# A change to a kernel

A Trainium2 kernel in raw Bass. Each change is traced through the code before it is run; then its result is given, and at the end why.

## The inputs

The reference program's inputs, by name, type and shape:

~~~text
x: float32 [32, 256, 256]
adj: float32 [256, 256]
L0_gnn_weight: float32 [256, 256]
L0_gnn_bias: float32 [256]
L0_ffn_weight: float32 [256, 256]
L1_gnn_Wq: float32 [256, 256]
L1_gnn_Wk: float32 [256, 256]
L1_gnn_Wv: float32 [256, 256]
L1_ffn_W: float32 [7, 160, 160]
L1_ffn_b: float32 [7, 160]
~~~

## The kernel

This version passes the check below. Parts that the changes do not touch are left out, as marked.

~~~python
from contextlib import ExitStack
import concourse.bass as bass
from concourse import mybir
from concourse.alu_op_type import AluOpType as ALU
ACT = mybir.ActivationFunctionType
AX = mybir.AxisListType
F32 = mybir.dt.float32
BF16 = mybir.dt.bfloat16
I32 = mybir.dt.int32
F32R = mybir.dt.float32r
PARTS = ("high", "low")
PRODUCTS = ((0, 0), (0, 1), (1, 0))
P = 128
EPS = 1e-5
FP8_MAX = 448.0
AMAX_FLOOR = 1e-12
MAGIC_SHIFT = float(1 << 20)
# ... lines 18 to 29 left out
def mlp_columns(layers, ge):
# ... lines 31 to 34 left out
    at, start = {}, 0
    for name, width in widths.items():
        at[name] = slice(start, start + width)
        start += width
    return at, start
def adj_ffn_kernel(nc, x, adj, adj_turned, gnn_w, gnn_b, ffn_w, wq, wk, wv_turned, mlp, layers, ge, out):
    B, N, D = x.shape
    LAYERS, GE = layers, ge
    NT = N // P
    DT = D // P
    TILES = B * NT
    UB = 2
    UT = UB * NT
    UNITS = B // UB
    UW = UT * D
    BW = NT * D
    REM = GE - P
# ... lines 52 to 56 left out
    SENT = 2
    HALF = SLOTS // 2
# ... lines 59 to 64 left out
    with ExitStack() as ctx:
        def sb(name, shape, dt=F32):
            return ctx.enter_context(nc.sbuf_tensor(name, shape, dt))
        def sem(name):
            return ctx.enter_context(nc.semaphore(name))
        AHEAD = 3
        PIECES = 4
        x_all = sb("x_all", [P, TILES, D])
        xn_all = sb("xn_all", [P, TILES, D])
# ... lines 74 to 80 stand in the diff
        ffn_w_sb = sb("ffn_w_sb", [P, DT, D])
        ffn_wq = sb("ffn_wq", [P, DT, D], BF16)
        qk_w = [sb(f"qk_w_{part}", [P, DT, D], F32R) for part in PARTS]
        wv_t = [sb(f"wv_t_{part}", [P, DT, D], F32R) for part in PARTS]
        at, mlp_width = mlp_columns(LAYERS, GE)
        mlp_sb = sb("mlp_sb", [P, mlp_width])
        w_sq = mlp_sb[:, at["sq"]].rearrange("p (l e) -> p l e", l=HID)
        w_mm, w_rr, w_mr = w_sq[:, :, 0:P], w_sq[:, :, P:2 * P], w_sq[:, :, 2 * P:2 * P + REM]
        w_rm = mlp_sb[:, at["rm"]].rearrange("p (l c e) -> p l c e", l=HID, c=CHUNKS)
        w_in = mlp_sb[:, at["in"]]
        w_in_m = w_in[:, 0:N_POS_USED * P].rearrange("p (a e) -> p a e", a=N_POS_USED)
        w_in_r = w_in[:, N_POS_USED * P:].rearrange("p (a e) -> p a e", a=N_POS_USED)
        w6_m, w6_r = mlp_sb[:, at["out_m"]], mlp_sb[:, at["out_r"]]
        b_main, b_rem, b_out = mlp_sb[:, at["b_main"]], mlp_sb[:, at["b_rem"]], mlp_sb[:, at["b_out"]]
        iota_p = sb("iota_p", [P, P])
        iota_slot = iota_p[:, 0:TILES]
        before = sb("before", [P, P])
# ... lines 98 to 100 left out
        buf_w = sb("buf_w", [P, UW])
        buf_m = sb("buf_m", [P, UW])
        buf_t = sb("buf_t", [P, UW])
        buf_n = sb("buf_n", [P, UW])
# ... lines 105 to 109 left out
        q_rows = sb("q_rows", [P, UT, D], BF16)
        q_t = sb("q_t", [P, UB, DT, N], BF16)
# ... lines 112 to 116 left out
        shift = sb("shift", [P, 4, UT])
        std = sb("std", [P, 4, UT])
        rstd = sb("rstd", [P, 4, UT])
        amax_u = sb("amax_u", [P, UNITS])
        amax_p = sb("amax_p", [P, 2])
        amax = sb("amax", [P, 2])
        fscale = sb("fscale", [P, 2])
        fscale_up = sb("fscale_up", [P, 1])
        finv = sb("finv", [P, 2])
        fout = sb("fout", [P, 1])
        most = sb("most", [P, 1])
        most_i = sb("most_i", [P, 1], I32)
        total_i = sb("total_i", [1, 1], I32)
        found = sb("found", [P, N_POS_USED, SLOTS])
# ... lines 131 to 136 stand in the diff
        y_t = [b[:].rearrange("p (b e n) -> p b e n", b=UB, e=DT) for b in (buf_m, buf_t)]
        wq_sb, wk_sb = (buf_r[:, i * DT * D:(i + 1) * DT * D].rearrange("p (e d) -> p e d", e=DT) for i in (0, 1))
        wv_raw = q_t[:].rearrange("p b e n -> p (b e n)").bitcast(F32)
        xn_b = tiles(buf_n)
        rel_32 = buf_r[:].rearrange("p (b m n) -> p b m n", b=UB, m=NT)
        rel_sq = buf_w[:].rearrange("p (b m n) -> p b m n", b=UB, m=NT)
        hit = adj_t[:, 0, :].rearrange("p (t i) -> p t i", t=UT)
# ... lines 144 to 146 left out
        mask = free[:, 0:2 * TILES].rearrange("p (a t) -> p a t", a=2)
        pos, slot_of, back_sum, result = (free[:, i * TILES:(i + 1) * TILES] for i in (2, 3, 4, 5))
# ... lines 149 to 184 left out
        def unit(buf, k):
            return buf[:, bass.ds(UT * k, UT), :] if not isinstance(k, int) else buf[:, UT * k:UT * (k + 1), :]
        def block_of(rows, j):
            return rows[:, :, bass.ds(SLOTS * j, SLOTS)] if not isinstance(j, int) else rows[:, :, SLOTS * j:SLOTS * (j + 1)]
        def half(buf, k, b):
            t = UT * k + NT * b
            return buf[:, bass.ds(t, NT), :] if not isinstance(k, int) else buf[:, t:t + NT, :]
        def column(buf, k):
            return buf[:, bass.ds(k, 1)] if not isinstance(k, int) else buf[:, k:k + 1]
        def after(k, first=0):
            return k >= first if isinstance(k, int) else True
        x_loaded = [sem("x_loaded_even"), sem("x_loaded_odd")]
        adj_loaded, gnn_loaded, ffn_loaded = sem("adj_loaded"), sem("gnn_loaded"), sem("ffn_loaded")
# ... lines 198 to 205 stand in the diff
        ln_rstd = [sem(f"ln{i}_rstd") for i in range(4)]
        ln_rows = [sem(f"ln{i}_rows") for i in range(4)]
# ... lines 208 to 215 stand in the diff
        q_turned, q_t_ready, ffn_done, x2_added = sem("q_turned"), sem("q_t_ready"), sem("ffn_done"), sem("x2_added")
        xt_turned, xt_moved, qk_done, qk_moved = sem("xt_turned"), sem("xt_moved"), sem("qk_done"), sem("qk_moved")
# ... lines 218 to 221 left out
        sq_ready, ss_done, norm_ready, inv_ready = sem("sq_ready"), sem("ss_done"), sem("norm_ready"), sem("inv_ready")
        att_done, x3_added = sem("att_done"), sem("x3_added")
# ... lines 224 to 230 stand in the diff
        parcels_sent, parcels_in, all_arrived = sem("parcels_sent"), sem("parcels_in"), sem("all_arrived")
        part_turned, part_moved, unpack_step = sem("part_turned"), sem("part_moved"), sem("unpack_step")
# ... lines 233 to 243 left out
        clip_step, all_back, final_step, final_ready = sem("clip_step"), sem("all_back"), sem("final_step"), sem("final_ready")
        def rows_of(w):
# ... lines 246 to 257 stand in the diff
        @block.sync
        def _(sp):
            for par in range(2):
                sp.dma_start(unit(x_all, par), unit(x_rows, par)).then_inc(x_loaded[par], 16)
            sp.dma_start(wv_raw.rearrange("p (e d) -> p e d", e=DT), rows_of(wv_turned)).then_inc(wv_loaded, 16)
# ... lines 263 to 271 left out
            def store(k):
# ... lines 273 to 280 left out
                sp.dma_start(unit(out_rows, k)[:, :, OUTPUT_COL + OUTPUT_W:D],
                             unit(x_all, k)[:, :, OUTPUT_COL + OUTPUT_W:D]).then_inc(base_right, 16)
# ... lines 283 to 290 left out
            sp.wait_ge(base_left, 16 * UNITS)
            sp.wait_ge(base_right, 16 * UNITS)
# ... lines 293 to 306 stand in the diff
            pool.tensor_copy(ident_bf[:], ident[:]).then_inc(consts_ready, 1)
            pool.iota(iota_p[:], [[1, P]], base=1, channel_multiplier=0, allow_small_or_imprecise_dtypes=True)
# ... lines 309 to 312 left out
            pool.iota(iota_up[:], [[1, NIB]], base=1, channel_multiplier=0,
                      allow_small_or_imprecise_dtypes=True).then_inc(consts_ready, 1)
            pool.wait_ge(gnn_loaded, 32)
            def add_bias(k):
                pool.wait_ge(ln_rows[0], k + 1)
# ... lines 318 to 329 stand in the diff
                else:
                    pool.wait_ge(exponent_ready, k)
                pool.tensor_tensor(tiles(buf_w), unit(xn_all, k),
                                   fscale_up[:].unsqueeze(1).to_broadcast([P, UT, D]), ALU.mult).then_inc(scaled_ready, 1)
            def at_least_normal(k):
                pool.wait_ge(exponent_ready, k + 1)
                stand_alone(pool, "pool")
                pool.tensor_scalar(buf_m[:], buf_m[:], LEAST_MAGIC, None, ALU.max).then_inc(magic_ready, 1)
            def rounded(k):
                pool.wait_ge(summed_ready, k + 1)
                if after(k, 1):
                    pool.wait_ge(q_turned, k)
                pool.tensor_tensor(q_rows[:].rearrange("p t d -> p (t d)"), buf_t[:], buf_m[:],
                                   ALU.subtract).then_inc(q_ready, 1)
            def add_rows(k):
                pool.wait_ge(ln_rows[3], k + 1)
                pool.tensor_tensor(unit(x_all, k), unit(x_all, k), unit(xn_all, k), ALU.add).then_inc(base_ready, 1)
            def low_relations(k):
                for b in range(UB):
# ... lines 349 to 351 left out
                    pool.tensor_tensor(rel_t[1][:, b], rel_32[:, b], rel_t[0][:, b].bitcast(F32),
                                       ALU.subtract).then_inc(rel_low, 1)
            at_least_normal(AHEAD - 1)
            rounded(AHEAD - 1)
            def phase_b(k, final=None):
                more = final is None or final + AHEAD < UNITS
                if more:
                    scale_up(k + AHEAD)
# ... lines 360 to 369 left out
                phase_b(k)
            for k in range(UNITS - AHEAD, UNITS):
# ... lines 372 to 379 stand in the diff
            pool.memset(f_rows, 0.0).then_inc(zeroed, 1)
        @block.scalar
        def _(act):
# ... lines 383 to 385 left out
            def root(n, k, src=None):
                act.wait_ge(ln_moments[n], k + 1)
                act.activation(std[:, n], mv[:, :, 1], ACT.Sqrt, bias=eps[:, 0:1]).then_inc(ln_std[n], 1)
            def spread(n, k):
                act.wait_ge(ln_moments[n], k + 1)
                stand_alone(act, "act")
                for i in range(UT):
                    ins = act.activation(xn_all[:, UT * k + i, :], x_all[:, UT * k + i, :], ACT.Square,
                                         bias=nmean[:, i:i + 1], accum_out=squares[:, i:i + 1])
                ins.then_inc(ln_squares[n], 1)
                act.wait_ge(ln_squares[n], k + 1)
                act.activation(std[:, n], squares[:], ACT.Sqrt, scale=1.0 / D, bias=eps[:, 0:1]).then_inc(ln_std[n], 1)
            def scale_rows(n, k):
                act.wait_ge(ln_shift[n], k + 1)
                stand_alone(act, "act")
                for i in range(UT):
                    ins = act.activation(xn_all[:, UT * k + i, :], x_all[:, UT * k + i, :], ACT.Identity,
                                         scale=rstd[:, n, i:i + 1], bias=shift[:, n, i:i + 1])
                ins.then_inc(ln_rows[n], 1)
            act.wait_ge(consts_ready, 1)
            root(0, 0)
            def move_y(k, par, b):
                act.wait_ge(y_done, UB * k + b + 1)
                act.copy(y_t[par][:, b].rearrange("p e n -> p (e n)"), psum[:, Y[b], :]).then_inc(y_moved, 1)
# ... lines 410 to 430 left out
            act.copy(wv_t[0][:].rearrange("p e d -> p (e d)"), wv_raw).then_inc(weights_high, 1)
# ... lines 432 to 434 left out
                phase_a(2 * j + 2, 0)
            for k in range(UNITS - 3, UNITS):
# ... lines 437 to 445 stand in the diff
                act.wait_ge(ln_shift[2], k)
                stand_alone(act, "act")
                for i in range(UT):
                    ins = act.activation(xn_b[:, i, :], x_all[:, UT * k + i, :], ACT.Identity,
                                         scale=rstd[:, 2, i:i + 1], bias=shift[:, 2, i:i + 1])
                ins.then_inc(ln_rows[2], 1)
            def move_q(k):
                act.wait_ge(q_turned, k + 1)
                act.copy(q_t[:].rearrange("p b e n -> p (b e n)"), psum[:, QT, :].bitcast(BF16)).then_inc(q_t_ready, 1)
            def move_xt(k):
                for b in range(UB):
                    act.wait_ge(xt_turned, UB * k + b + 1)
                    act.copy(xn_t[0][:, :, b, :], psum[:, XT[b], :].rearrange("p (e n) -> p e n", e=DT)).then_inc(xt_moved, 1)
            def move_qk(k, e):
                act.wait_ge(qk_done, DT * k + e + 1)
                act.copy(qk_t[0][:, e].rearrange("p b n -> p (b n)"), psum[:, QK[e], :]).then_inc(qk_moved, 1)
            def move_v(k, b):
                act.wait_ge(v_done, UB * k + b + 1)
                act.copy(v_sb[0][:, b].rearrange("p m d -> p (m d)"), psum[:, VB[b], :]).then_inc(v_moved, 1)
            def high_relations(k):
                for b in range(UB):
                    act.wait_ge(rel_masked, UB * k + b + 1)
                    act.copy(rel_t[0][:, b], rel_32[:, b]).then_inc(rel_high, 1)
            def square_relations(k, scaled_later):
                if scaled_later:
                    act.wait_ge(exponent_ready, k + AHEAD + 1)
                for b in range(UB):
                    act.activation(rel_sq[:, b], rel_32[:, b], ACT.Square).then_inc(sq_ready, 1)
# ... lines 474 to 483 stand in the diff
            move_q(1)
            def phase_b(k, final=None):
                nxt = final is None or final + 1 < UNITS
                nxt2 = final is None or final + 2 < UNITS
# ... lines 488 to 494 left out
                if nxt2:
                    move_q(k + 2)
# ... lines 497 to 518 left out
            def high_layer(l):
                act.copy(mm_parts[l % 2][0], w_mm[:, l, :])
                act.copy(rm_parts[l % 2][0], w_rm[:, l]).then_inc(layer_high, 1)
            def mlp_block(j):
# ... lines 523 to 525 left out
                for h in range(2):
                    act.wait_ge(f_turned, 2 * j + h + 1)
                    act.copy(f_t[:, h, :], psum[:, FT[h], :]).then_inc(f_t_ready, 1)
# ... lines 529 to 554 left out
            for h in range(2):
# ... lines 556 to 561 left out
                act.activation(part, part, ACT.Relu, scale=-1.0, bias=ones[:, 0:1]).then_inc(part_onehots, 1)
            move_part(0, 0)
            mlp_block(0)
            act.wait_ge(total_int, 1)
# ... lines 566 to 570 left out
            act.wait_ge(most_int, 1)
# ... lines 572 to 577 left out
        def _(pe):
            pe.wait_ge(adj_loaded, 16)
            pe.wait_ge(gnn_loaded, 32)
            def y_part(k, par):
                pe.wait_ge(ln_rows[0], k + 1)
                for b in range(UB):
                    if after(k, 1):
                        pe.wait_ge(y_moved, UB * (k - 1) + b + 1)
                    for e in range(DT):
                        for m in range(NT):
                            mm = pe.matmul(psum[:, Y[b], e * N:(e + 1) * N],
                                           xn_a[par][:, b * NT + m, e * P:(e + 1) * P], adj_t[:, m, :],
                                           start=m == 0, stop=m == NT - 1)
                    mm.then_inc(y_done, 1)
            def gnn_part(k, par):
                for b in range(UB):
# ... lines 594 to 596 left out
                    for h in range(NT):
                        for e in range(DT):
                            mm = pe.matmul(psum[:, G[b], h * D:(h + 1) * D],
# ... lines 600 to 607 stand in the diff
                    y_part(2 * j + par, par)
                    gnn_part(2 * j + par - 1, 1 - par)
            gnn_part(UNITS - 1, 1)
            pe.wait_ge(att_loaded, 48)
            for i in range(DT):
                for e in range(DT):
# ... lines 614 to 633 stand in the diff
                        pe.wait_ge(xt_low, b + 1)
                    for h in range(NT):
                        for e in range(DT):
                            mm = pe.matmul(psum[:, FFN[b], h * D:(h + 1) * D], q_t[:, b, e, h * P:(h + 1) * P],
                                           ffn_wq[:, e, :], start=e == 0, stop=e == DT - 1)
                    mm.then_inc(ffn_done, 1)
            def turn_x(k, ffn_ahead=1):
                pe.wait_ge(ln_rows[2], k + 1)
                pe.wait_ge(x2_added, UB * (k + ffn_ahead + 1))
                for b in range(UB):
                    for e in range(DT):
                        for m in range(NT):
                            at = (e * NT + m) * P
                            mm = pe.transpose(psum[:, XT[b], at:at + P], xn_b[:, b * NT + m, e * P:(e + 1) * P], ident[:])
                    mm.then_inc(xt_turned, 1)
            def qk(k):
# ... lines 650 to 652 left out
                for o in range(DT):
# ... lines 654 to 656 left out
                    for i, (e, w, x) in enumerate(steps):
                        mm = pe.matmul(psum[:, QK[o], :], qk_w[w][:, e, o * P:(o + 1) * P],
                                       xn_t[x][:, e].rearrange("p b n -> p (b n)"), start=i == 0, stop=i == len(steps) - 1)
                    mm.then_inc(qk_done, 1)
            def values(k, b):
                if after(k, 1):
                    pe.wait_ge(x3_added, UB * (k - 1) + b + 1)
                for m in range(NT):
                    steps = [(e, x, w) for x, w in PRODUCTS for e in range(DT)]
                    for i, (e, x, w) in enumerate(steps):
                        mm = pe.matmul(psum[:, VB[b], m * D:(m + 1) * D], xn_t[x][:, e, b, m * P:(m + 1) * P],
                                       wv_t[w][:, e, :], start=i == 0, stop=i == len(steps) - 1)
                mm.then_inc(v_done, 1)
            def relations(k):
                pe.wait_ge(qk_moved, DT * (k + 1))
                pe.wait_ge(qk_low, DT * (k + 1))
                for b in range(UB):
                    for m in range(NT):
                        steps = [(e, x, q) for x, q in PRODUCTS for e in range(DT)]
                        for i, (e, x, q) in enumerate(steps):
                            mm = pe.matmul(psum[:, REL[b], m * N:(m + 1) * N], xn_t[x][:, e, b, m * P:(m + 1) * P],
                                           qk_t[q][:, e, b, :], start=i == 0, stop=i == len(steps) - 1)
                    mm.then_inc(rel_done, 1)
            def attend(k):
                for b in range(UB):
                    pe.wait_ge(rel_high, UB * k + b + 1)
                    pe.wait_ge(v_low, UB * k + b + 1)
                    for h in range(NT):
                        steps = [(m, r, v) for r, v in PRODUCTS for m in range(NT)]
                        for i, (m, r, v) in enumerate(steps):
                            if h == 0 and r == 1 and m == 0:
                                pe.wait_ge(rel_low, UB * k + b + 1)
                            mm = pe.matmul(psum[:, ATT[b], h * D:(h + 1) * D], rel_t[r][:, b, m, h * P:(h + 1) * P],
                                           v_sb[v][:, b, m, :], start=i == 0, stop=i == len(steps) - 1)
                    mm.then_inc(att_done, 1)
            def sum_squares(k):
# ... lines 693 to 695 left out
                for b in range(UB):
                    for h in range(NT):
                        for m in range(NT):
                            mm = pe.matmul(psum[:, SS, b * NT + h:b * NT + h + 1], rel_sq[:, b, m, h * P:(h + 1) * P],
# ... lines 700 to 731 left out
            def mlp_block(j):
                pe.wait_ge(f_ready, j + 1)
                for h in range(2):
                    for s in range(HALF):
                        mm = pe.transpose(psum[:, FT[h], s * P:(s + 1) * P], f_rows[:, h * HALF + s, :], ident[:])
                    mm.then_inc(f_turned, 1)
                for c in range(CHUNKS):
# ... lines 739 to 742 left out
                    if c == CHUNKS // 2:
                        for r in range(CHUNKS):
                            mm = pe.matmul(psum[REM * r:REM * (r + 1), RB, :], w_in_r[:, r % 2, :], f_t[:, r // 2, :],
                                           start=True, stop=True)
                        mm.then_inc(rem_done, 1)
                for l in range(1, HID + 1):
# ... lines 749 to 776 left out
                    for c in range(CHUNKS):
                        for i, (w, x) in enumerate(PRODUCTS):
                            mm = pe.matmul(psum[:, MAIN[c], :], rm_parts[(l - 1) % 2][w][:, c, :],
                                           hid_r_parts[(l - 1) % 2][x], start=False, stop=i == len(PRODUCTS) - 1)
                        mm.then_inc(main_done[c], 1)
# ... lines 782 to 789 left out
                for s in range(HALF):
                    mm = pe.transpose(psum[:, FT[0], s * P:(s + 1) * P], last_sb[:, s * P:(s + 1) * P], ident[:])
                mm.then_inc(last_turned, 1)
# ... lines 793 to 799 stand in the diff
                    pe.wait_ge(parcels_in, g)
                for i in range(GROUP):
                    if i % (GROUP // 2) == 0:
                        pe.wait_ge(parcels_ready, 2 * g + i // (GROUP // 2) + 1)
                    mm = pe.matmul(psum[:, ARRIVE, 0:SENT * TILES], to_part[:, i, :],
                                   parcels[:, i].rearrange("p f t -> p (f t)"), start=i == 0, stop=i == GROUP - 1)
                mm.then_inc(parcels_sent, 1)
            def turn_part(g):
# ... lines 808 to 811 left out
                for i in range(GROUP):
                    if not after(g, 1) and i % (GROUP // 2) == 0:
                        pe.wait_ge(part_onehots, 1 + i // (GROUP // 2))
                    mm = pe.transpose(psum[:, TURN[i // per], i % per * P:(i % per + 1) * P], to_part[:, i, :], ident[:])
                mm.then_inc(part_turned, 1)
            def send_back(g, which):
# ... lines 818 to 821 left out
                for i in range(GROUP):
                    mm = pe.matmul(psum[:, BACK[i // per], i % per * TILES:(i % per + 1) * TILES],
                                   to_part_t[which][:, i, :], results, start=True, stop=True)
                mm.then_inc(sent_back, 1)
            turn_part(0)
            send(0)
            pe.wait_ge(most_int, 1)
# ... lines 829 to 835 left out
            pe.wait_ge(total_int, 1)
# ... lines 837 to 849 left out
        def _(dve):
# ... lines 851 to 874 left out
            def mean(n, k):
                dve.tensor_scalar(nmean[:], sums[:], -1.0 / D, None, ALU.mult).then_inc(ln_moments[n], 1)
            def scale_and_shift(n, k):
# ... lines 878 to 882 left out
                if n == 2:
                    dve.scalar_tensor_tensor(out=shift[:, n], in0=mv[:, :, 0], scalar=-1.0, in1=rstd[:, n],
                                             op0=ALU.mult, op1=ALU.mult).then_inc(ln_shift[n], 1)
                else:
                    dve.tensor_tensor(shift[:, n], nmean[:], rstd[:, n], ALU.mult).then_inc(ln_shift[n], 1)
            def low(dst, src, high, s=None):
                ins = dve.tensor_tensor(dst, src, high.bitcast(F32), ALU.subtract)
                if s is not None:
                    ins.then_inc(s, 1)
            def exponents(m, w):
                return dve.tensor_scalar(m.bitcast(I32), w.bitcast(I32), EXPONENT_BITS, HALF_BIT,
                                         ALU.bitwise_and, ALU.bitwise_or)
# ... lines 895 to 904 stand in the diff
                dve.wait_ge(wq_step, 2)
                dve.tensor_scalar(fscale[:, 1:2], finv[:, 1:2], FP8_MAX, None, ALU.mult).then_inc(wq_step, 1)
            def weight_exponents():
                dve.wait_ge(wq_step, 3)
                dve.tensor_scalar(wa, w_flat, fscale[:, 1:2], MAGIC_SHIFT, ALU.mult, ALU.mult).then_inc(wq_step, 1)
                dve.wait_ge(wq_step, 4)
                exponents(wb, wa).then_inc(wq_step, 1)
            def weight_rounded():
                dve.wait_ge(wq_step, 5)
                at_least(wb).then_inc(wq_step, 1)
                dve.wait_ge(wq_step, 6)
                dve.scalar_tensor_tensor(out=wa, in0=w_flat, scalar=fscale[:, 1:2], in1=wb,
                                         op0=ALU.mult, op1=ALU.add).then_inc(wq_step, 1)
                dve.wait_ge(wq_step, 7)
                dve.tensor_tensor(ffn_wq[:].rearrange("p e d -> p (e d)"), wa, wb, ALU.subtract).then_inc(ffn_wq_ready, 1)
# ... lines 920 to 937 left out
            def see_amax(k):
                dve.wait_ge(ln_rows[1], k + 1)
                dve.tensor_reduce(column(amax_u, k), unit(xn_all, k).rearrange("p t d -> p (t d)"), AX.X, ALU.max,
                                  apply_absolute_value=True).then_inc(amax_seen, 1)
            def phase_a(k, par, j3, final=None):
                nxt3 = final is None or final + 3 < UNITS
                add_gnn(k)
                if final == UNITS - 1:
                    moments(1, k, nth=0)
                    see_amax(k - 1)
                    normalise(1, k, lambda i: xn_all[:, UT * k + i, :])
                    return
                mean(1, k)
                if nxt3:
# ... lines 952 to 957 stand in the diff
            for k in range(3):
                first_norm(k, k % 2, k // 2)
                first_rows(k, k % 2)
                if k == 1:
# ... lines 962 to 967 stand in the diff
            with dve.Fori(0, UNITS // 2 - 2) as j:
                phase_a(2 * j + 1, 1, j + 2)
                phase_a(2 * j + 2, 0, j + 2)
            for k in range(UNITS - 3, UNITS):
                phase_a(k, k % 2, 0, final=k)
# ... lines 973 to 990 stand in the diff
                if after(k, 1):
                    dve.wait_ge(q_ready, k)
                exponents(buf_m[:], buf_w[:]).then_inc(exponent_ready, 1)
            def add_magic(k):
                dve.wait_ge(magic_ready, k + 1)
# ... lines 996 to 1002 stand in the diff
                at_least(buf_m[:]).then_inc(magic_ready, 1)
            def first_rounded(k):
                add_magic(k)
                dve.wait_ge(summed_ready, k + 1)
# ... lines 1007 to 1015 stand in the diff
                    dve.wait_ge(ffn_done, UB * k + b + 1)
                    dve.scalar_tensor_tensor(out=half(x_all, k, b), in0=psum[:, FFN[b], :].rearrange("p (h d) -> p h d", h=NT),
                                             scalar=fout[:, 0:1], in1=half(x_all, k, b),
                                             op0=ALU.mult, op1=ALU.add).then_inc(x2_added, 1)
                dve.wait_ge(x2_added, UB * (k + 1))
            def mask_relations(k, b):
# ... lines 1022 to 1025 left out
                dve.tensor_tensor(rel_32[:, b], psum[:, REL[b], :].rearrange("p (m n) -> p m n", m=NT), adj_nat[:],
                                  ALU.mult).then_inc(rel_masked, 1)
# ... lines 1028 to 1040 left out
            def hits(k):
# ... lines 1042 to 1044 left out
                dve.scalar_tensor_tensor(
                    out=hit, in0=unit(xn_all, k)[:, :, NIBBLES_COL:NIBBLES_COL + NIBBLES * NIB], scalar=0.5,
                    in1=iota_down[:].unsqueeze(1).to_broadcast([P, UT, NIBBLES * NIB]),
                    op0=ALU.is_gt, op1=ALU.mult).then_inc(hits_ready, 1)
            def first_hits(k):
                dve.wait_ge(hits_ready, k + 1)
                dve.tensor_reduce(unit(code, k), hit.rearrange("p t (g i) -> p t g i", g=NIBBLES),
                                  AX.X, ALU.max).then_inc(codes_ready, 1)
# ... lines 1053 to 1058 left out
            def low_xt(k):
                for b in range(UB):
                    dve.wait_ge(xt_moved, UB * k + b + 1)
                    low(xn_t[1][:, :, b, :], psum[:, XT[b], :].rearrange("p (e n) -> p e n", e=DT), xn_t[0][:, :, b, :], xt_low)
            def low_qk(k, e):
                dve.wait_ge(qk_moved, DT * k + e + 1)
                low(qk_t[1][:, e].rearrange("p b n -> p (b n)"), psum[:, QK[e], :],
                    qk_t[0][:, e].rearrange("p b n -> p (b n)"), qk_low)
            def low_v(k, b):
# ... lines 1068 to 1074 stand in the diff
            dve.wait_ge(weights_high, 2)
            low(qk_w[1][:].rearrange("p e d -> p (e d)"), psum[:, PREP, :], qk_w[0][:].rearrange("p e d -> p (e d)"), weights_low)
            first_rounded(1)
# ... lines 1078 to 1083 left out
            def phase_b(k, final=None):
                nxt = final is None or final + 1 < UNITS
                nxt2 = final is None or final + 2 < UNITS
                more = final is None or final + AHEAD < UNITS
# ... lines 1088 to 1119 left out
            for k in range(UNITS - AHEAD, UNITS):
                phase_b(k, final=k)
            add_att(UNITS - 1)
            moments(3, UNITS - 1, nth=0)
            nibbles(UNITS - 2)
            normalise(3, UNITS - 1, lambda i: xn_all[:, UT * (UNITS - 1) + i, :])
            nibbles(UNITS - 1)
            def xn_col(c):
                return xn_all[:, :, c]
            dve.tensor_scalar(mask[:, 0], xn_col(MUL_COL), 0.5, None, ALU.is_ge).then_inc(mask_step, 1)
            dve.wait_ge(mask_step, 1)
# ... lines 1131 to 1137 stand in the diff
            by_tile = feats[:, 0:NIBBLES, :].rearrange("p f t -> p t f")
            dve.tensor_scalar(by_tile, code, -1.0, float(NIB), ALU.mult, ALU.add).then_inc(feats_step, 1)
            dve.wait_ge(feats_step, 1)
            dve.scalar_tensor_tensor(out=by_tile, in0=code, scalar=0.0, in1=by_tile,
                                     op0=ALU.is_gt, op1=ALU.mult).then_inc(feats_step, 1)
            dve.tensor_copy(sent_of[:, 1, :], xn_col(OPCODE_COL)).then_inc(feats_step, 1)
            dve.wait_ge(feats_step, 2)
            dve.tensor_tensor(by_tile, by_tile, places[:].unsqueeze(1).to_broadcast([P, TILES, NIBBLES]),
                              ALU.mult).then_inc(feats_step, 1)
            dve.wait_ge(feats_step, 4)
            dve.tensor_reduce(sent_of[:, 0, :], by_tile, AX.X, ALU.add).then_inc(feats_step, 1)
            dve.wait_ge(sums_done, 1)
            dve.tensor_copy(total_i[:], psum[0:1, COUNTS, 1:2]).then_inc(total_int, 1)
            dve.tensor_copy(packed[:, 0:1], psum[:, COUNTS, 0:1]).then_inc(place_step, 1)
            dve.tensor_scalar(used, iota_slot, pos[:, TILES - 1:TILES], None, ALU.is_le).then_inc(place_step, 1)
            dve.wait_ge(place_step, 1)
            dve.tensor_scalar(place_i[:, 0], iota_slot, packed[:, 0:1], -1.0, ALU.add, ALU.add).then_inc(place_step, 1)
# ... lines 1155 to 1160 left out
            dve.tensor_scalar(place, place_i, 1.0, None, ALU.add).then_inc(place_step, 1)
            dve.wait_ge(place_step, 6)
            dve.tensor_tensor(place[:, 0], place[:, 0], used, ALU.mult).then_inc(place_step, 1)
# ... lines 1164 to 1171 left out
            def send(g, which):
# ... lines 1173 to 1179 left out
                dve.tensor_tensor(parcels, sel[which].unsqueeze(2).to_broadcast([P, GROUP, SENT, TILES]),
                                  sent_of.unsqueeze(1).to_broadcast([P, GROUP, SENT, TILES]), ALU.mult).then_inc(pick_step, 1)
                dve.wait_ge(pick_step, 3 * g + 2)
                dve.tensor_reduce(sent, parcels, AX.X, ALU.add).then_inc(pick_step, 1)
# ... lines 1184 to 1189 left out
                for h in range(2):
                    some = slice(h * GROUP // 2, (h + 1) * GROUP // 2)
                    shape = [P, GROUP // 2, SENT, TILES]
                    dve.tensor_tensor(parcels[:, some], to_tile[which][:, some].unsqueeze(2).to_broadcast(shape),
                                      sent[:, some].unsqueeze(3).to_broadcast(shape), ALU.mult).then_inc(parcels_ready, 1)
            def take_in(g):
                dve.wait_ge(parcels_sent, g + 1)
                came = psum[:, ARRIVE, 0:SENT * TILES].rearrange("p (f t) -> p f t", f=SENT)
                if after(g, 1):
                    dve.wait_ge(parcels_in, g)
                    dve.tensor_tensor(arrived, came, arrived, ALU.add).then_inc(parcels_in, 1)
                else:
                    dve.tensor_copy(arrived, came).then_inc(parcels_in, 1)
            def low_layer(l, nth):
                dve.wait_ge(layer_high, nth)
# ... lines 1205 to 1212 stand in the diff
            dve.wait_ge(most_int, 1)
            longest = dve.value_load(most_i[0:1, 0:1])
# ... lines 1215 to 1232 left out
            def mlp_block(j):
# ... lines 1234 to 1239 left out
                for l in range(RELUS):
# ... lines 1241 to 1247 left out
                    for c in range(1, CHUNKS, 2):
                        dve.wait_ge(main_done[c], RELUS * j + l + 1)
                        dve.tensor_scalar(hid[c], psum[:, MAIN[c], :], b_main[:, l:l + 1], 0.0,
                                          ALU.add, ALU.max).then_inc(hid_ready[c], 1)
# ... lines 1252 to 1331 left out
def lay_out_mlp(w, b):
# ... lines 1333 to 1336 left out
    at, width = mlp_columns(layers, ge)
# ... lines 1338 to 1340 left out
    turned = w.transpose(2, 0, 1)[:, 1:1 + hid]
# ... lines 1342 to 1379 left out
~~~

## The check

Each version is built for the chip and then run in the instruction-level simulator with its race detector on. The run must end, and the outputs must be finite and agree with the reference within bounds. A version can fail by a data race, a semaphore race, a deadlock, NaN or inf, wrong values, a read of memory that it has not written, or a refusal by the build. The simulator fills memory that was never written with NaN and refuses most reads of bytes that still belong to an earlier tile.

## Change 1, to the kernel above

~~~diff
--- before.py
+++ after.py
@@ -74,7 +74,7 @@
         ident = sb("ident", [P, P])
         ident_bf = sb("ident_bf", [P, P], BF16)
         eps = sb("eps", [P, 1])
-        ones = sb("ones", [P, TILES])
+        ones = sb("ones", [P, P])
         adj_nat = sb("adj_nat", [P, NT, N])
         adj_t = sb("adj_t", [P, NT, N])
         gnn_w_sb = sb("gnn_w_sb", [P, DT, D])
@@ -131,6 +131,7 @@
         packed = sb("packed", [P, SLOTS])
         psum = ctx.enter_context(nc.psum_tensor("psum", [P, 8, 512], F32))
         bias_bc = q_rows[:, 0:2, :].rearrange("p t d -> p (t d)").bitcast(F32)
+        diagonal = q_rows[:, 2:UT, :].rearrange("p t d -> p (t d)").bitcast(F32).rearrange("p (a i) -> p a i", a=2)
         def tiles(buf):
             return buf[:].rearrange("p (t d) -> p t d", d=D)
         xn_a = [tiles(buf_n), tiles(buf_w)]
@@ -198,8 +199,8 @@
         wv_loaded, att_loaded, mlp_loaded = sem("wv_loaded"), sem("att_loaded"), sem("mlp_loaded")
         consts_ready, zeros_ready = sem("consts_ready"), sem("zeros_ready")
         ident_ready = sem("ident_ready")
-        ln_squares = [sem(f"ln{i}_squares") for i in range(4)]
-        ln_shift = [sem(f"ln{i}_shift") for i in range(4)]
+        ln_squares = {i: sem(f"ln{i}_squares") for i in (1, 3)}
+        ln_shift = {i: sem(f"ln{i}_shift") for i in (1, 2, 3)}
         ln_stats = [sem(f"ln{i}_stats") for i in range(4)]
         ln_moments = [sem(f"ln{i}_moments") for i in range(4)]
         ln_std = [sem(f"ln{i}_std") for i in range(4)]
@@ -208,8 +209,11 @@
         y_done, y_moved, gnn_done, bias_added = sem("y_done"), sem("y_moved"), sem("gnn_done"), sem("bias_added")
         x1_added, amax_seen = sem("x1_added"), sem("amax_seen")
         prep_done, prep_moved = sem("prep_done"), sem("prep_moved")
-        amax_parts, amax_ready, scale_step, scales_ready = (
-            sem("amax_parts"), sem("amax_ready"), sem("scale_step"), sem("scales_ready"))
+        amax_parts, amax_spread, amax_all, amax_ready = (
+            sem("amax_parts"), sem("amax_spread"), sem("amax_all"), sem("amax_ready"))
+        scale_step, scales_ready = sem("scale_step"), sem("scales_ready")
+        half_scaled, half_step = sem("half_scaled"), sem("half_step")
+        half_q, half_q_turned, half_q_t = sem("half_q"), sem("half_q_turned"), sem("half_q_t")
         wq_step, ffn_wq_ready = sem("wq_step"), sem("ffn_wq_ready")
         scaled_ready, exponent_ready, magic_ready = sem("scaled_ready"), sem("exponent_ready"), sem("magic_ready")
         summed_ready, q_ready = sem("summed_ready"), sem("q_ready")
@@ -224,7 +228,7 @@
         hits_ready, codes_ready, base_ready = sem("hits_ready"), sem("codes_ready"), sem("base_ready")
         base_left, base_right, output_stored = sem("base_left"), sem("base_right"), sem("output_stored")
         mask_step, feats_step, slots_step = sem("mask_step"), sem("feats_step"), sem("slots_step")
-        counted, most_ready, most_int, total_int = sem("counted"), sem("most_ready"), sem("most_int"), sem("total_int")
+        counted, most_step, most_int, total_int = sem("counted"), sem("most_step"), sem("most_int"), sem("total_int")
         sums_done, place_step, zeroed = sem("sums_done"), sem("place_step"), sem("zeroed")
         part_distance, part_onehots = sem("part_distance"), sem("part_onehots")
         pick_step, onehots, parcels_ready = sem("pick_step"), sem("onehots"), sem("parcels_ready")
@@ -246,12 +250,13 @@
             return w.rearrange("(t p) d -> p t d", p=P)
         waited = {}
         def stand_alone(engine, name):
-            if name not in waited:
-                waited[name] = sem(f"waited_{name}")
-            engine.sem_inc(waited[name], 1)
+            if not waited:
+                waited["waited"] = sem("waited")
+            engine.sem_inc(waited["waited"], 1)
         Y, G = (1, 2), (3, 4)
         QT, QK, FFN, VB, REL, XT, ATT, SS = 0, (1, 2), (3, 4), (5, 6), (1, 2), (3, 4), (5, 6), 7
         PREP = 7
+        AMAX, HALF_QT = (6, 5), (0, 5)
         MAIN, RB, LAST, FT = (1, 2, 3, 4), 5, 0, (6, 7)
         COUNTS, ARRIVE, TURN, BACK = 0, 5, (1, 2, 3, 4), (5, 6)
         block = ctx.enter_context(nc.Block())
@@ -293,14 +298,13 @@
             sp.wait_ge(output_stored, 16 * PIECES)
         @block.gpsimd
         def _(pool):
+            pool.memset(eps[:], EPS)
+            pool.memset(ones[:], 1.0).then_inc(consts_ready, 1)
             pool.memset(ident[:], 0.0).then_inc(zeros_ready, 1)
-            pool.wait_ge(zeros_ready, 1)
+            pool.memset(before[:], 1.0).then_inc(zeros_ready, 1)
+            pool.wait_ge(zeros_ready, 2)
             pool.affine_select(out=ident[:], in_=ident[:], compare_op=ALU.not_equal, fill=1.0, base=0,
                                pattern=[[-1, P]], channel_multiplier=1).then_inc(ident_ready, 1)
-            pool.memset(eps[:], EPS)
-            pool.memset(ones[:], 1.0).then_inc(consts_ready, 1)
-            pool.memset(before[:], 1.0).then_inc(zeros_ready, 1)
-            pool.wait_ge(zeros_ready, 2)
             pool.affine_select(out=before[:], in_=before[:], compare_op=ALU.is_gt, fill=0.0, base=0,
                                pattern=[[1, P]], channel_multiplier=-1)
             pool.wait_ge(ident_ready, 1)
@@ -318,12 +322,8 @@
                 pool.tensor_tensor(unit(x_all, k), unit(x_all, k),
                                    bias_bc.unsqueeze(1).to_broadcast([P, UT, D]), ALU.add).then_inc(bias_added, 1)
             add_bias(0)
-            pool.wait_ge(amax_parts, 1)
-            pool.partition_all_reduce(amax[:, 1:2], amax_p[:, 1:2], P, bass.bass_isa.ReduceOp.max).then_inc(amax_ready, 1)
             with pool.Fori(1, UNITS) as k:
                 add_bias(k)
-            pool.wait_ge(amax_parts, 2)
-            pool.partition_all_reduce(amax[:, 0:1], amax_p[:, 0:1], P, bass.bass_isa.ReduceOp.max).then_inc(amax_ready, 1)
             def scale_up(k):
                 if after(k, 4):
                     pool.wait_ge(ss_done, k - 3)
@@ -372,8 +372,6 @@
                 phase_b(k, final=k)
             add_rows(UNITS - 2)
             add_rows(UNITS - 1)
-            pool.wait_ge(counted, 1)
-            pool.partition_all_reduce(most[:], pos[:, TILES - 1:TILES], P, bass.bass_isa.ReduceOp.max).then_inc(most_ready, 1)
             pool.wait_ge(feats_step, 3)
             pool.memset(results, 0.0)
             pool.memset(result, 0.0)
@@ -437,9 +435,13 @@
                 phase_a(k, k % 2, final=k)
             act.wait_ge(prep_done, 1)
             act.copy(qk_w[0][:].rearrange("p e d -> p (e d)"), psum[:, PREP, :]).then_inc(weights_high, 1)
+            def scale_up_halves():
+                act.wait_ge(scales_ready, 1)
+                for b, scaled in ((0, half_scaled), (1, scaled_ready)):
+                    act.activation(buf_w[:, b * BW:(b + 1) * BW], half(xn_all, 0, b).rearrange("p t d -> p (t d)"), ACT.Copy,
+                                   scale=fscale_up[:, 0:1]).then_inc(scaled, 1)
             def scale_up(k):
-                if k:
-                    act.wait_ge(exponent_ready, k)
+                act.wait_ge(exponent_ready, k)
                 act.activation(buf_w[:], unit(xn_all, k).rearrange("p t d -> p (t d)"), ACT.Copy,
                                scale=fscale_up[:, 0:1]).then_inc(scaled_ready, 1)
             def rows_b(k):
@@ -474,10 +476,12 @@
             def root_norm(k):
                 act.wait_ge(ss_done, k + 1)
                 act.activation(std[:, 0], psum[:, SS, 0:UT], ACT.Sqrt).then_inc(norm_ready, 1)
-            act.wait_ge(scales_ready, 1)
-            scale_up(0)
+            scale_up_halves()
             scale_up(1)
-            move_q(0)
+            for b, turned, moved in ((0, half_q_turned, half_q_t), (1, q_turned, q_t_ready)):
+                act.wait_ge(turned, 1)
+                act.copy(q_t[:, b].rearrange("p e n -> p (e n)"),
+                         psum[:, HALF_QT[b], 0:BW // 2].bitcast(BF16)).then_inc(moved, 1)
             scale_up(2)
             root(2, 0)
             move_xt(0)
@@ -600,8 +604,12 @@
                                            y_t[par][:, b, e, h * P:(h + 1) * P], gnn_w_sb[:, e, :],
                                            start=e == 0, stop=e == DT - 1)
                     mm.then_inc(gnn_done, 1)
+            def spread_amax(of, nth):
+                pe.wait_ge(amax_spread, nth)
+                pe.matmul(psum[:, AMAX[of], 0:P], ones[:], diagonal[:, of], start=True, stop=True).then_inc(amax_all, 1)
             y_part(0, 0)
             y_part(1, 1)
+            spread_amax(1, 1)
             gnn_part(0, 0)
             with pe.Fori(1, UNITS // 2) as j:
                 for par in range(2):
@@ -614,20 +622,28 @@
                     mm = pe.matmul(psum[:, PREP, i * D:(i + 1) * D], wq_sb[:, e, i * P:(i + 1) * P], wk_sb[:, e, :],
                                    start=e == 0, stop=e == DT - 1)
             mm.then_inc(prep_done, 1)
+            spread_amax(0, 2)
             def turn_q(k):
-                pe.wait_ge(q_ready, k + 1)
                 if after(k, 1):
+                    pe.wait_ge(q_ready, k + 1)
                     pe.wait_ge(q_t_ready, k)
-                bank = psum[:, QT, :].bitcast(BF16)
-                for b in range(UB):
+                for b in range(UB):
+                    bank = psum[:, QT if after(k, 1) else HALF_QT[b], :].bitcast(BF16)
+                    if not after(k, 1):
+                        pe.wait_ge((half_q, q_ready)[b], 1)
                     for e in range(DT):
                         for m in range(NT):
-                            at = ((b * DT + e) * NT + m) * P
+                            at = (((b if after(k, 1) else 0) * DT + e) * NT + m) * P
                             mm = pe.transpose(bank[:, at:at + P], q_rows[:, b * NT + m, e * P:(e + 1) * P], ident_bf[:])
+                    if not after(k, 1) and b == 0:
+                        mm.then_inc(half_q_turned, 1)
                 mm.then_inc(q_turned, 1)
             def ffn(k):
-                pe.wait_ge(q_t_ready, k + 1)
-                for b in range(UB):
+                if after(k, 1):
+                    pe.wait_ge(q_t_ready, k + 1)
+                for b in range(UB):
+                    if not after(k, 1):
+                        pe.wait_ge((half_q_t, q_t_ready)[b], 1)
                     if after(k, 2):
                         pe.wait_ge(xt_low, UB * (k - 2) + b + 1)
                     elif k == 1:
@@ -793,7 +809,8 @@
             pe.wait_ge(counted, 1)
             counts = pos[:, TILES - 1:TILES]
             pe.matmul(psum[:, COUNTS, 0:1], before[:], counts, start=True, stop=True)
-            pe.matmul(psum[0:TILES, COUNTS, 1:2], ones[:], counts, start=True, stop=True).then_inc(sums_done, 1)
+            pe.matmul(psum[0:TILES, COUNTS, 1:2], ones[:, 0:TILES], counts, start=True, stop=True)
+            pe.matmul(psum[0:1, COUNTS, P:2 * P], counts, ident[:], start=True, stop=True).then_inc(sums_done, 1)
             def send(g):
                 pe.wait_ge(part_onehots, g + 2)
                 if after(g, 1):
@@ -895,10 +912,17 @@
             def at_least(m):
                 return dve.tensor_scalar(m, m, LEAST_MAGIC, None, ALU.max)
             w_flat = ffn_w_sb[:].rearrange("p e d -> p (e d)")
-            wa, wb = buf_n[:, 0:DT * D], buf_n[:, DT * D:2 * DT * D]
+            wa, wb = (half(xn_all, UNITS - 1, b).rearrange("p t d -> p (t d)") for b in range(UB))
+            def spread_out(of, nth):
+                dve.wait_ge(amax_parts, nth)
+                dve.wait_ge(consts_ready, 2)
+                dve.tensor_scalar(diagonal[:, of], ident[:], amax_p[:, of:of + 1], None, ALU.mult).then_inc(amax_spread, 1)
+            def most_of_all(of, nth):
+                dve.wait_ge(amax_all, nth)
+                dve.tensor_reduce(amax[:, of:of + 1], psum[:, AMAX[of], 0:P], AX.X, ALU.max).then_inc(amax_ready, 1)
             def weight_scale():
+                most_of_all(1, 1)
                 dve.wait_ge(amax_ready, 1)
-                dve.wait_ge(consts_ready, 3)
                 dve.tensor_scalar(amax[:, 1:2], amax[:, 1:2], AMAX_FLOOR, None, ALU.max).then_inc(wq_step, 1)
                 dve.wait_ge(wq_step, 1)
                 dve.reciprocal(finv[:, 1:2], amax[:, 1:2]).then_inc(wq_step, 1)
@@ -952,6 +976,11 @@
                     first_norm(k + 3, 1 - par, j3)
                 if after(k, 1):
                     see_amax(k - 1)
+                if final == UNITS - 3:
+                    weight_scale()
+                    weight_exponents()
+                if final == UNITS - 2:
+                    weight_rounded()
                 scale_and_shift(1, k)
                 if nxt3:
                     first_rows(k + 3, 1 - par)
@@ -962,6 +991,7 @@
                     dve.wait_ge(ffn_loaded, 16)
                     dve.tensor_reduce(amax_p[:, 1:2], ffn_w_sb[:].rearrange("p e d -> p (e d)"), AX.X, ALU.max,
                                       apply_absolute_value=True).then_inc(amax_parts, 1)
+                    spread_out(1, 1)
             dve.wait_ge(weights_high, 1)
             low(wv_t[1][:].rearrange("p e d -> p (e d)"), wv_raw, wv_t[0][:].rearrange("p e d -> p (e d)"), weights_low)
             phase_a(0, 0, 1)
@@ -973,18 +1003,19 @@
             see_amax(UNITS - 1)
             dve.wait_ge(amax_seen, UNITS)
             dve.tensor_reduce(amax_p[:, 0:1], amax_u[:], AX.X, ALU.max).then_inc(amax_parts, 1)
-            weight_scale()
+            spread_out(0, 2)
+            most_of_all(0, 2)
             dve.wait_ge(amax_ready, 2)
             dve.tensor_scalar(amax[:, 0:1], amax[:, 0:1], AMAX_FLOOR, None, ALU.max).then_inc(scale_step, 1)
             dve.wait_ge(scale_step, 1)
             dve.reciprocal(finv[:, 0:1], amax[:, 0:1]).then_inc(scale_step, 1)
             dve.wait_ge(scale_step, 2)
-            dve.tensor_scalar(fscale[:, 0:1], finv[:, 0:1], FP8_MAX, None, ALU.mult).then_inc(scale_step, 1)
-            dve.wait_ge(scale_step, 3)
-            dve.tensor_scalar(fscale_up[:], fscale[:, 0:1], MAGIC_SHIFT, None, ALU.mult).then_inc(scales_ready, 1)
+            dve.tensor_scalar(fscale_up[:], finv[:, 0:1], FP8_MAX, MAGIC_SHIFT, ALU.mult, ALU.mult).then_inc(scales_ready, 1)
+            dve.tensor_scalar(fscale[:, 0:1], finv[:, 0:1], FP8_MAX, None, ALU.mult).then_inc(scales_ready, 1)
+            dve.wait_ge(scales_ready, 2)
             dve.wait_ge(wq_step, 3)
             dve.reciprocal(finv[:], fscale[:]).then_inc(scale_step, 1)
-            dve.wait_ge(scale_step, 4)
+            dve.wait_ge(scale_step, 3)
             dve.tensor_tensor(fout[:], finv[:, 0:1], finv[:, 1:2], ALU.mult).then_inc(scale_step, 1)
             def take_exponents(k):
                 dve.wait_ge(scaled_ready, k + 1)
@@ -996,7 +1027,32 @@
                 dve.scalar_tensor_tensor(out=buf_t[:], in0=unit(xn_all, k).rearrange("p t d -> p (t d)"),
                                          scalar=fscale[:, 0:1], in1=buf_m[:],
                                          op0=ALU.mult, op1=ALU.add).then_inc(summed_ready, 1)
-            weight_exponents()
+            def half_of(buf, b):
+                return buf[:, b * BW:(b + 1) * BW]
+            def first_half_rows():
+                dve.wait_ge(half_scaled, 1)
+                exponents(half_of(buf_m, 0), half_of(buf_w, 0)).then_inc(half_step, 1)
+                dve.wait_ge(half_step, 1)
+                at_least(half_of(buf_m, 0)).then_inc(half_step, 1)
+                dve.wait_ge(half_step, 2)
+                dve.scalar_tensor_tensor(out=half_of(buf_t, 0), in0=half(xn_all, 0, 0).rearrange("p t d -> p (t d)"),
+                                         scalar=fscale[:, 0:1], in1=half_of(buf_m, 0),
+                                         op0=ALU.mult, op1=ALU.add).then_inc(half_step, 1)
+                dve.wait_ge(half_step, 3)
+                dve.tensor_tensor(q_rows[:, 0:NT, :].rearrange("p t d -> p (t d)"), half_of(buf_t, 0), half_of(buf_m, 0),
+                                  ALU.subtract).then_inc(half_q, 1)
+            def second_half_rows():
+                dve.wait_ge(scaled_ready, 1)
+                exponents(half_of(buf_m, 1), half_of(buf_w, 1)).then_inc(exponent_ready, 1)
+                dve.wait_ge(exponent_ready, 1)
+                at_least(half_of(buf_m, 1)).then_inc(magic_ready, 1)
+                dve.wait_ge(magic_ready, 1)
+                dve.scalar_tensor_tensor(out=half_of(buf_t, 1), in0=half(xn_all, 0, 1).rearrange("p t d -> p (t d)"),
+                                         scalar=fscale[:, 0:1], in1=half_of(buf_m, 1),
+                                         op0=ALU.mult, op1=ALU.add).then_inc(summed_ready, 1)
+                dve.wait_ge(summed_ready, 1)
+                dve.tensor_tensor(q_rows[:, NT:UT, :].rearrange("p t d -> p (t d)"), half_of(buf_t, 1), half_of(buf_m, 1),
+                                  ALU.subtract).then_inc(q_ready, 1)
             def first_magic(k):
                 take_exponents(k)
                 dve.wait_ge(exponent_ready, k + 1)
@@ -1007,9 +1063,8 @@
                 if k:
                     dve.wait_ge(q_turned, k)
                 dve.tensor_tensor(q_rows[:].rearrange("p t d -> p (t d)"), buf_t[:], buf_m[:], ALU.subtract).then_inc(q_ready, 1)
-            first_magic(0)
-            first_rounded(0)
-            weight_rounded()
+            first_half_rows()
+            second_half_rows()
             first_magic(1)
             def add_ffn(k):
                 for b in range(UB):
@@ -1068,7 +1123,7 @@
                 dve.wait_ge(v_moved, UB * k + b + 1)
                 low(v_sb[1][:, b].rearrange("p m d -> p (m d)"), psum[:, VB[b], :],
                     v_sb[0][:, b].rearrange("p m d -> p (m d)"), v_low)
-            dve.wait_ge(scale_step, 5)
+            dve.wait_ge(scale_step, 4)
             add_ffn(0)
             moments(2, 0)
             normalise(2, 0, lambda i: xn_b[:, i, :])
@@ -1131,7 +1186,7 @@
             dve.scalar_tensor_tensor(out=mask[:, 1], in0=xn_col(MARK_COL), scalar=0.5, in1=mask[:, 0],
                                      op0=ALU.is_ge, op1=ALU.mult).then_inc(mask_step, 1)
             dve.wait_ge(mask_step, 2)
-            dve.tensor_tensor_scan(pos, ones[:], mask[:, 1], 0.0, ALU.mult, ALU.add).then_inc(counted, 1)
+            dve.tensor_tensor_scan(pos, ones[:, 0:TILES], mask[:, 1], 0.0, ALU.mult, ALU.add).then_inc(counted, 1)
             dve.wait_ge(counted, 1)
             dve.tensor_tensor(slot_of, pos, mask[:, 1], ALU.mult).then_inc(slots_step, 1)
             dve.wait_ge(codes_ready, UNITS)
@@ -1205,8 +1260,10 @@
                 low(mm_parts[l % 2][1], w_mm[:, l, :], mm_parts[l % 2][0])
                 low(rm_parts[l % 2][1], w_rm[:, l], rm_parts[l % 2][0], layer_low)
             send(0, 0)
-            dve.wait_ge(most_ready, 1)
-            dve.tensor_copy(most_i[:], most[:]).then_inc(most_int, 1)
+            dve.wait_ge(sums_done, 1)
+            dve.tensor_reduce(most[0:1], psum[0:1, COUNTS, P:2 * P], AX.X, ALU.max).then_inc(most_step, 1)
+            dve.wait_ge(most_step, 1)
+            dve.tensor_copy(most_i[0:1], most[0:1]).then_inc(most_int, 1)
             for l in (0, 1):
                 low_layer(l, l + 1)
             take_in(0)
~~~

### Trace

1. Hunks in order.
- `ones` grows to [P,P]. `diagonal` is a new view on `q_rows[:, 2:UT]`.
- `ln_squares` and `ln_shift` become dicts. New semaphores are `amax_spread`, `amax_all` and five for the half steps. `most_ready` becomes `most_step`. The `stand_alone` semaphore is shared.
- `AMAX` = banks (6, 5), `HALF_QT` = banks (0, 5).
- Pool: memsets reordered, three `partition_all_reduce` calls and their waits removed.
- ACT: unit 0 scaled and moved in halves.
- PE: `spread_amax` twice, split `turn_q(0)` and `ffn(0)`, an extra count matmul.
- DVE: `wa`/`wb` move to `xn_all`, `spread_out` and `most_of_all` are new, weight work moves into `phase_a`, scale counts renumbered, half-row functions, `most` reduced from PSUM.

2. Shapes. A bank holds 512 fp32. `psum[:, QK[o], :]` takes UB*N = 512, so N=256 and NT=2. `psum[:, Y[b], e*N...]` fills DT*N=512, so DT=2, D=256, UT=4, BW=512, UW=1024. `q_rows[:, 2:4]` is 512 bf16 = 256 fp32, which splits into a=2 by 128: `diagonal[:, of]` is [P,128], the shape of `ident`. `bias_bc` keeps rows 0:2, so the two views are disjoint.

3. Constants. Do PE and DVE see finished `ones` and `ident`? `consts_ready` goes 1 at `ones`, 2 at the `ident_bf` copy, which follows `pool.wait_ge(ident_ready, 1)`, and 3 at `iota_up`. `spread_out` waits for 2, so ones, ident and ident_bf are written. PE reaches `ones` through `amax_spread`. `zeros_ready` 2 now covers both memsets before either select. ACT's wait for 1 still stands after `eps`.

4. The DVE wait for `consts_ready` 3 is gone. Who orders the iotas before `hits`? `add_bias` comes later on the Pool queue, and its `bias_added` must precede the DVE update of `x_all`; the waiting line in `add_gnn` is left out. A printed link exists too: pool `at_least_normal(2)` raises `magic_ready` to 3 and `add_magic` waits `magic_ready, k + 1` for k=2, if used in the hidden loop. Both come after the iotas in the Pool queue.

5. Weight amax. At k=1 the reduce gives `amax_parts` 1 and `spread_out(1, 1)` gives `amax_spread` 1. PE runs `y_part(0,0)`, `y_part(1,1)`, then waits for 1. `y_part(1,1)` needs `ln_rows[0]` 2, from `first_rows(1, 1)`, issued before. No cycle. The product ones.T @ diag puts amax_p[n] in column n on every row; the max over 128 columns is the global maximum, in fp32. Bank 5 is outside Y (1,2), G (3,4) and PREP 7, and DVE reads it at `final == UNITS - 3` after `amax_all` 1.

6. Scratch. `half(xn_all, UNITS - 1, b)` is 512 wide, equal to DT*D. Is that unit live at UNITS-3 or UNITS-2? Printed `spread(1,k)` and `scale_rows(1,k)` touch only unit k; LN0 rows live in `buf_n`/`buf_w`. The last unit is written by `normalise(1, UNITS-1, ...)` on DVE, issued after `weight_rounded`. ACT's `phase_a` body is left out, but the final DVE trip uses `moments` instead of `mean`, matching `root` rather than `spread`. `see_amax(UNITS-1)` comes later, so it sees rows and not weights.

7. `wq_step`: floor 1, reciprocal 2, fscale 3, wa 4, exponents 5, at_least 6, wa 7. Every wait matches. `most_of_all(1,1)` raises `amax_ready` to 1 before its wait.

8. Activation amax. `amax_parts` 2, `amax_spread` 2, PE after `prep_done`, bank 6, `amax_all` 2, `amax_ready` 2. PE matmuls complete in order, so `amax_all` 2 also frees both halves of `diagonal` before `second_half_rows` writes `q_rows[:, NT:UT]`. Rows 0:2 held the bias; unit UNITS-1 has been normalised by then, which needs its bias added.

9. Scales. `scale_step` is 1, 2, then `scales_ready` 1 (`fscale_up`) and 2 (`fscale`). ACT needs only `fscale_up` and waits for 1; both increments are on DVE in FIFO order. DVE waits for 2, then reciprocal gives `scale_step` 3 and fout 4; the waits read 3 and 4. Multiplying by 2^20 last is exact, so the value is unchanged.

10. Half steps. ACT writes buf_w half 0 (`half_scaled` 1) and half 1 (`scaled_ready` 1). DVE: `half_step` 1, 2, 3, then `half_q` 1; second half gives `exponent_ready`, `magic_ready`, `summed_ready`, `q_ready` = 1 each. `scale_up(1)` waits `exponent_ready` 1, after DVE has read both halves. `first_magic(1)` waits `scaled_ready` 2 and `q_ready` 1; later counts are unshifted, so Pool's wait for `exponent_ready` 3 still means unit 2.

11. PE `turn_q(0)`: b=0 writes bank 0 bf16 columns 0..511 on `half_q`, b=1 writes bank 5 on `q_ready`. ACT copies `0:BW // 2` = 256 fp32 = 512 bf16, in (e, n) order as `at` lays it. ACT on bank 0 and PE on bank 5 do not collide. The DVE read of bank 5 ended long before. `ffn(0)` waits `half_q_t`, then `q_t_ready`. `values(0, 0)` reuses bank 5 after that PE wait, and `values(0, 1)` bank 6 after the DVE max. `turn_q(1)` waits `q_t_ready` 1; ACT is FIFO, so bank 0 has been read too.

12. Does a `stand_alone` semaphore raised by ACT and Pool race? The printed code has no wait on `waited`, so no wait can be met by the wrong increment.

13. Removed key uses. `ln_shift[0]` and `ln_squares[0]`, `[2]`: printed uses are `root(0, 0)` without them and `ln_shift[2]`, kept. `first_norm` and `normalise` are left out. Net semaphores rise by one; the total cannot be formed. `ones` adds under 512 bytes.

14. Counts. The third matmul has lhsT [P,1] and rhs [P,128], output row 0, columns 128..255 of bank 0: each partition's count. Its `start` clears bits and not data, so columns 0 and 1 survive. DVE waits `sums_done`, then `most_step`, then writes `most_i[0:1]`, the only row `value_load` takes. PE may reuse bank 0 as LAST only after `most_int` 1. The Pool wait on `counted` is covered by `feats_step` 3, later on DVE.

15. Weighing. The riskiest new access is `wa`/`wb` in the last unit of `xn_all`, closed by the waits on `ln_std[1]` and `ln_rstd[1]` in `normalise(1, k, ...)`, whose increments follow `weight_rounded`. Next is `diagonal` inside `q_rows`, closed by `dve.wait_ge(amax_all, nth)`. Unseen remain the semaphore total and the `phase_a` bodies. No fault follows from the printed lines, so the version is expected to pass.

Verdict before the run: it passes the check (chance of passing: 80 in 100).

### Result

The version passed the check. It also gave the right result on a Trainium2 chip.

## Why change 1 passed

A near version failed with a data race:

~~~text
PsumBankConflict: PSUM bank conflict (core 0): PE WRITE(psum) and the earlier Activation READ(psum) both use PSUM bank 0, partitions 0-31, and nothing orders them: the earlier instruction is Activation instruction #193 and engine PE is only synchronized with Activation instructions through #191.
Prior Instruction I-557 : ACT TensorCopy wait:S[half_q_turned]>=1 out=[dt.bfloat16@q_t_set:[[1024, 128], [1, 512]]] in=[dt.bfloat16@psum_set:[[8192, 128], [1, 512]]]  update:S[half_q_t]++1
[cut]
~~~

From that version to this one:

~~~diff
--- before.py
+++ after.py
@@ -257,5 +257,5 @@
         QT, QK, FFN, VB, REL, XT, ATT, SS = 0, (1, 2), (3, 4), (5, 6), (1, 2), (3, 4), (5, 6), 7
         PREP = 7
-        AMAX = (6, 5)
+        AMAX, HALF_QT = (6, 5), (0, 5)
         MAIN, RB, LAST, FT = (1, 2, 3, 4), 5, 0, (6, 7)
         COUNTS, ARRIVE, TURN, BACK = 0, 5, (1, 2, 3, 4), (5, 6)
@@ -482,5 +482,5 @@
                 act.wait_ge(turned, 1)
                 act.copy(q_t[:, b].rearrange("p e n -> p (e n)"),
-                         psum[:, QT, b * BW // 2:(b + 1) * BW // 2].bitcast(BF16)).then_inc(moved, 1)
+                         psum[:, HALF_QT[b], 0:BW // 2].bitcast(BF16)).then_inc(moved, 1)
             scale_up(2)
             root(2, 0)
@@ -628,11 +628,11 @@
                     pe.wait_ge(q_ready, k + 1)
                     pe.wait_ge(q_t_ready, k)
-                bank = psum[:, QT, :].bitcast(BF16)
-                for b in range(UB):
+                for b in range(UB):
+                    bank = psum[:, QT if after(k, 1) else HALF_QT[b], :].bitcast(BF16)
                     if not after(k, 1):
                         pe.wait_ge((half_q, q_ready)[b], 1)
                     for e in range(DT):
                         for m in range(NT):
-                            at = ((b * DT + e) * NT + m) * P
+                            at = (((b if after(k, 1) else 0) * DT + e) * NT + m) * P
                             mm = pe.transpose(bank[:, at:at + P], q_rows[:, b * NT + m, e * P:(e + 1) * P], ident_bf[:])
                     if not after(k, 1) and b == 0:
~~~

The place most easily broken is unit 0's split transpose. ACT copies half 0 out of PSUM once `half_q_turned` is 1. PE then goes on to half 1 after `pe.wait_ge((half_q, q_ready)[b], 1)`, and `q_ready` comes from DVE's second half, which does not depend on ACT having finished that copy. `HALF_QT = (0, 5)` keeps them apart: half 0 stays in bank 0 and half 1 goes to bank 5.

In the near version both halves used `psum[:, QT, :]`, bf16 columns 0..511 and 512..1023 of bank 0. The bytes are disjoint but the bank is the same. The message shows this pair: the ACT copy I-557, waiting `half_q_turned` and raising `half_q_t`, against a PE write in bank 0. The rule, in the message and in the Trainium skill's PSUM page, is that two engines must be ordered per bank and quadrant, not per byte.

Bank 5 is free at that point: DVE's `most_of_all(1, 1)` read it much earlier, and `values(0, 0)` writes it only after `ffn(0)` has waited for `q_t_ready`. `turn_q(1)` waits `q_t_ready` 1, which the in-order ACT queue raises after both copies, so bank 0 is safe again.

The trace in hindsight. The forecast was right. Step 11 decided it: ACT on bank 0 and PE on bank 5 at the same time, with bank 5 free before and guarded after. Step 4 (order of the iotas before `hits`), step 6 (`phase_a` on ACT) and step 13 (`first_norm`, `normalise`, the semaphore total) rested partly on left-out lines. The build and the clean run settle the total and show no race there; the chip run gave the right result as well. Step 15 ranked the scratch in `xn_all` and `diagonal` as riskiest, while the near version broke at the bank that step 11 had checked.

To carry over. When one PSUM evacuation is split so that a reader starts on the first part while PE still writes the second, check that the parts lie in different banks (or quadrants) or that a semaphore orders them; disjoint columns of one bank are not enough.
